# A change to a kernel

A Trainium2 kernel in raw Bass. Each change is traced through the code before it is run; then its result is given, and at the end why.

## The inputs

The reference program's inputs, by name, type and shape:

~~~text
x: float32 [4, 256, 256]
ctx_2048: float32 [4, 256, 256]
L0_ffn_router_weight: float32 [16, 256]
L0_ffn_router_bias: float32 [16]
L0_ffn_gate_up_proj: float32 [16, 256, 512]
L0_ffn_gate_up_proj_bias: float32 [16, 512]
L0_ffn_down_proj: float32 [16, 256, 256]
L0_ffn_down_proj_bias: float32 [16, 256]
~~~

## The kernel

This version passes the check below. Parts that the changes do not touch are left out, as marked.

~~~python
import math
from contextlib import ExitStack
import concourse.bass as bass
from concourse import mybir
F32 = mybir.dt.float32
F32R = mybir.dt.float32r
BF16 = mybir.dt.bfloat16
F16 = mybir.dt.float16
U32 = mybir.dt.uint32
I32 = mybir.dt.int32
ALU = mybir.AluOpType
ACT = mybir.ActivationFunctionType
AX = mybir.AxisListType
P = 128
NEG = -1.0e30
EPS = 1e-5
ALPHA = 1.702
LIMIT = 7.0
TOP_K = 4
WARM_UP = 36
def xattn_moe(nc, x, ctx_in, w_router, b_router, w_gu, b_gu, w_dn, b_dn, score_dram, out):
    B, S, D = x.shape
    E = w_router.shape[0]
    H = 16
    HD = D // H
    PAIRS = H // 2
    T = B * S
    NT = T // P
    TB = S // P
    KD = D // P
    F = w_dn.shape[1]
    FD = F // P
    SC = 1.0 / HD ** 0.5
    ST = 64
    UNITS = 6
    W = KD * 2 * F + FD * D
    NB = T * TOP_K // P + E - 1
    NB_PAD = NB + NB % 2
    XG = 6
    LAST = 3
    NS = NB - LAST
    ST_RING, P_RING = 4, 12
    assert (B, TB, KD, FD, E, P * 8) == (4, 2, 2, 2, 16, T)
    y_dram = nc.dram_tensor("y_rows", (T + P, D + E), F32, kind="Internal").ap()
    acc = [nc.dram_tensor(f"acc_rows{j}", (T + P, D), F32, kind="Internal").ap() for j in range(2)]
    with ExitStack() as es:
        def sb(name, shape, dt=F32):
            return es.enter_context(nc.sbuf_tensor(name, shape, dt))
        def sem(name):
            return es.enter_context(nc.semaphore(name))
        ps = es.enter_context(nc.psum_tensor("ps", [P, 8, 512], F32))
        SCORE, WORK, PVB = (0, 1, 2, 3), (4, 5, 6), 7
        ident = sb("ident", [P, P])
        ident_b = sb("ident_b", [P, P], BF16)
        mask_diag = sb("mask_diag", [P, 4, P], BF16)
        iota_c = sb("iota_c", [P, P])
        tok_id = sb("tok_id", [P, NT])
        pad_id = sb("pad_id", [P, 1])
        row_i = sb("row_i", [P, 1], I32)
        row_e = sb("row_e", [P, 1], I32)
        row_j = sb("row_j", [P, 1], I32)
        row_0 = sb("row_0", [P, 1])
        row_f = sb("row_f", [P, 1])
        row_thr = sb("row_thr", [P, 1])
        expert_of = sb("expert_of", [P, P], F32R)
        before_b = sb("before_b", [P, P], BF16)
        ones_b = sb("ones_b", [P, P], BF16)
        sel_e = sb("sel_e", [P, E], BF16)
        iota_h = sb("iota_h", [P, P], F16)
        zeros = sb("zeros", [P, D + E])
        b_down = sb("b_down", [P, D])
        score_t = sb("score_t", [P, NT // 2, P])
        w_all = sb("w_all", [P, E, W])
        prob = w_all[:, 6:10, :].rearrange("p e (a n) -> p (e a) n", n=512)
        stacks = w_all[:, 10:16, :].rearrange("p e n -> p (e n)")
        half_st = 2 * TB * H * ST
        q_stack = stacks[:, 0:half_st].rearrange("p (a t h c) -> p a t h c", a=2, t=TB, h=H).bitcast(F32R)
        k_stack = stacks[:, half_st:2 * half_st].rearrange("p (a t h c) -> p a t h c", a=2, t=TB, h=H).bitcast(F32R)
        raw_b = w_all[:, 5, 0:2 * F]
        mid_b = w_all[:, 5, 2 * F:4 * F]
        x_tok = sb("x_tok", [P, NT, D])
        ctx_tok = sb("ctx_tok", [P, NT, D])
        y_ext = sb("y_ext", [P, NT, D + E])
        y = y_ext[:, :, 0:D]
        stats = sb("stats", [P, NT, 6])
        mv = sb("mv", [P, NT, 2])
        small = sb("small", [P, TB + 1])
        neg_half = small[:, 0:TB]
        one_f = small[:, TB:TB + 1]
        var_eps = sb("var_eps", [P, 2, NT])
        rstd = sb("rstd", [P, 2, NT])
        q_norm = sb("q_norm", [P, 2, TB, D])
        q_t = sb("q_t", [P, 2, PAIRS, S], F32R)
        k_t = sb("k_t", [P, 2, PAIRS, S], F32R)
        v_aug = sb("v_aug", [P, 2, TB, H, 32])
        neg_max = sb("neg_max", [P, 2, TB, 2, 2, 4])
        max_t = stacks[0:PAIRS, 2 * half_st:E * W - 10 * W].rearrange("p (a h s) -> p a h s", a=2, h=2).bitcast(F32R)
        o_t = sb("o_t", [P, 4, S])
        r_den = sb("r_den", [P, TB, H])
        attn = sb("attn", [P, TB, D])
        y_hi = sb("y_hi", [P, KD, 2, S], F32R)
        y_lo = sb("y_lo", [P, KD, 2, S], F32R)
        wr_sb = w_all[0:E, 4, 0:D]
        br_sb = sb("br_sb", [P, E])
        wr_t = sb("wr_t", [P, KD, 2 * E], F32R)
        bias_w = sb("bias_w", [P, 2 * F], BF16)
        bias_1 = sb("bias_1", [P, 2 * F], BF16)
        logits = sb("logits", [P, NT, E])
        top8 = sb("top8", [P, NT, 8])
        idx8 = sb("idx8", [P, NT, 8], U32)
        idx_f = sb("idx_f", [P, NT, TOP_K])
        logit_d = sb("logit_d", [P, NT, E])
        logit_e = sb("logit_e", [P, NT, E])
        top_s = sb("top_s", [P, NT])
        top_r = sb("top_r", [P, NT])
        onehot = sb("onehot", [P, NT * TOP_K, E])
        picked = sb("picked", [P, NT * TOP_K, E])
        mask = sb("mask", [P, NT, E], BF16)
        mask_rep = sb("mask_rep", [P, NT, E, 8], BF16)
        rank_i = sb("rank_i", [P, NT * TOP_K], I32)
        low_i = sb("low_i", [P, NT * TOP_K], I32)
        high_i = sb("high_i", [P, NT * TOP_K], I32)
        low_f = sb("low_f", [P, NT * TOP_K])
        vblk_f = sb("vblk_f", [P, NT * TOP_K])
        low_hot = stacks[:, 4 * W:4 * W + NT * TOP_K * P // 2].bitcast(F16).rearrange("p (j n) -> p j n", n=P)
        vblk_hot = sb("vblk_hot", [P, NT * TOP_K, P], F16)
# ... lines 127 to 155 left out
        w_late = sem("w_late")
        w_last = sem("w_last")
        v_pads = sem("v_pads")
        consts = sem("consts")
        pool_step = sem("pool_step")
        dve_step = sem("dve_step")
        var_ready = sem("var_ready")
        rstd_ready = sem("rstd_ready")
        small_t = sem("small_t")
        small_done = sem("small_done")
        q_norm_ready = sem("q_norm_ready")
        stack_hi = sem("stack_hi")
        stack_dup = sem("stack_dup")
        stack_lo = sem("stack_lo")
        v_ready = sem("v_ready")
        work_full = sem("work_full")
        work_act = sem("work_act")
        work_dve = sem("work_dve")
        max_rows = [[sem(f"max_rows{p}{h}") for h in range(2)] for p in range(2)]
        st_full = sem("st_full")
        exp_done = sem("exp_done")
        sel_done = sem("sel_done")
        pv_done = sem("pv_done")
        o_evac = sem("o_evac")
        y_ready = sem("y_ready")
        yhi_ready = sem("yhi_ready")
        raw_b_zero = sem("raw_b_zero")
        ffn_consts = sem("ffn_consts")
        tables_ready = sem("tables_ready")
        bias_ready = sem("bias_ready")
        zero_rows = sem("zero_rows")
        x1_ready = sem("x1_ready")
        acc_in = sem("acc_in")
        x1_out_done = [sem(f"x1_out{b}") for b in range(B)]
        b_down_in = sem("b_down_in")
        score_t_full = sem("score_t_full")
        score_t_ready = sem("score_t_ready")
        b_rows_full = sem("b_rows_full")
        b_rows_ready = sem("b_rows_ready")
        topd_ready = sem("topd_ready")
        tope_ready = sem("tope_ready")
        mask_ready = sem("mask_ready")
        mask_rep_ready = sem("mask_rep_ready")
        score_ready = sem("score_ready")
        y_out = sem("y_out")
        rank_full = sem("rank_full")
        count_full = sem("count_full")
        vblk_ready = sem("vblk_ready")
        vblk_hot_ready = sem("vblk_hot_ready")
        low_ready = sem("low_ready")
        dist_ready = sem("dist_ready")
        act_hot_ready = sem("act_hot_ready")
        low_hot_ready = sem("low_hot_ready")
        late_high_ready = sem("late_high_ready")
        live_ready = sem("live_ready")
        place_full = sem("place_full")
        pick_ready = sem("pick_ready")
        slots_full = sem("slots_full")
        slots_t_ready = sem("slots_t_ready")
        slot_full = sem("slot_full")
        slot_tok_ready = sem("slot_tok_ready")
        block_e_ready = sem("block_e_ready")
        x_got = [sem(f"x_got{r}") for r in range(XG)]
        xt_full = sem("xt_full")
        xt_ready = sem("xt_ready")
        gu_done = sem("gu_done")
        g_ready = sem("g_ready")
        u_ready = sem("u_ready")
        sig_ready = sem("sig_ready")
        glu_ready = sem("glu_ready")
        h_ready = sem("h_ready")
        ht_full = sem("ht_full")
        ht_ready = sem("ht_ready")
        dn_done = sem("dn_done")
        o_ready = sem("o_ready")
        added = [sem("added_even"), sem("added_odd")]
        back = [sem(f"back{j}") for j in range(4)]
        sum_ready = sem("sum_ready")
        row_hot_ready = sem("row_hot_ready")
        last_full = sem("last_full")
        out_dma = sem("out_dma")
        def fwait(eng, s, n):
            if not isinstance(n, int) or n > 0:
                eng.wait_ge(s, n)
        def slot(b):
            def of(kind, batch, numbers):
                return [(kind, batch, n) for n in numbers]
            old = b - 1
            if b + 1 < B:
                new = b + 1
                order = [("T", new, (0, 1, 2)), ("V", old, (4,)), ("T", new, (3, 4, 5)), ("V", old, (5,)),
                         ("S", b, (0,)), ("V", old, (6,)), ("T", new, (6,)), ("V", old, (7,)),
                         ("X", new, (0, 1)), ("S", b, (1,)), ("X", new, (2, 3)), ("S", b, (2,)),
                         ("O", old, (0, 1)), ("X", new, (4, 5)), ("T", new, (7,)), ("S", b, (3, 4)),
                         ("X", new, (6, 7)), ("V", b, (0,)), ("M", new, (0,)), ("X", new, (8, 9)),
                         ("V", b, (1,)), ("X", new, (10, 11)), ("S", b, (5,)), ("V", b, (2, 3)),
                         ("M", new, (1,))]
                if b == 0:
                    order.remove(("T", new, (3, 4, 5)))
                    order[1:1] = [("M", b, (1,)), ("T", new, (3, 4, 5))]
                if b == 2:
                    order.append(("Y", 0, (0,)))
            else:
                order = [("S", b, (0,)), ("V", old, (4, 5, 6, 7)), ("Y", 1, (0,)),
                         ("S", b, (1,)), ("O", old, (0, 1)), ("L", 0, (0,)), ("S", b, (2, 3, 4)),
                         ("V", b, (0,)), ("Y", 2, (0,)), ("S", b, (5,)), ("V", b, (1, 2)), ("R", 0, (0,)),
                         ("V", b, (3,)), ("L", 1, (0,)), ("V", b, (4, 5, 6, 7)), ("O", b, (0, 1)), ("R", 1, (0,))]
            return [u for kind, batch, numbers in order if batch >= 0 for u in of(kind, batch, numbers)]
        first = (("T", (0, 1, 2, 3, 4, 5)), ("X", (0, 1)), ("T", (6,)), ("X", (2, 3)), ("T", (7,)),
                 ("X", (4, 5, 6, 7, 8, 9, 10, 11)), ("M", (0,)))
        steps = [(kind, 0, n) for kind, numbers in first for n in numbers]
        for b in range(B):
            steps += [u for u in slot(b) if u not in steps]
        late = [("Y", B - 1, 0), ("L", 2, 0), ("R", 2, 0)]
        PARTS = [(0, NT // 2), (NT // 2, NT - TB), (NT - TB, NT)]
        def t_use(n):
            return (n // 2) % 2, n // 4, n % 2
        def x_use(n):
            half, n = n // 6, n % 6
            if n < 2:
                return 0, n, 4 * half, 4, P
            n -= 2
            return 1, n % 2, 4 * half + 2 * (n // 2), 2, S
        def st_unit(i):
            if i < 4:
                return i % 2, 2 * (i // 2), 2, 0, 0
            return i % 2, 0, 4, 1, P
        uses = [u for u in steps + late if u[0] in "TXMOYLR"]
        slot_of = {u: i for i, u in enumerate(uses)}
        def by_act(n):
            return t_use(n)[2] == 1 or n == 0
        emptied = []
        n_act = n_dve = 0
        for kind, b, n in uses:
            if kind == "T" and by_act(n):
                n_act += 1
                emptied.append((work_act, n_act))
            elif kind == "O" and n == 0:
                emptied.append(None)
            else:
                if kind == "O":
                    n_dve += 1
                    emptied[slot_of[("O", b, 0)]] = (work_dve, n_dve)
                n_dve += 1
                emptied.append((work_dve, n_dve))
        bank_of, before = [], []
        last_use = {}
        free, preamble = WORK + SCORE, None
        for u in steps + late:
            if u[0] == "S" and preamble is None:
                free, preamble = WORK, dict(last_use)
            if u in slot_of:
                bank = min(free, key=lambda k: last_use.get(k, -1))
                bank_of.append(bank)
                before.append(last_use.get(bank))
                last_use[bank] = slot_of[u]
        def work_bank(use):
            return bank_of[slot_of[use]]
        def stack_low(eng, b):
            par = b % 2
            eng.wait_ge(stack_hi, 2 * b + 2)
            eng.wait_ge(q_norm_ready, TB * (b + 1))
            src_q = q_norm[:, par, :, :].rearrange("p t (h d) -> p (t h) d", h=H)
            src_k = ctx_tok[:, TB * b:TB * b + TB, :].rearrange("p t (h d) -> p (t h) d", h=H)
            qs = q_stack[:, par, :, :, :].rearrange("p t h c -> p (t h) c")
            ks = k_stack[:, par, :, :, :].rearrange("p t h c -> p (t h) c")
            eng.tensor_tensor(ks[:, :, 48:64], src_k, ks[:, :, 0:16].bitcast(F32), ALU.subtract
                              ).then_inc(stack_lo, 1)
            eng.tensor_tensor(qs[:, :, 16:32], src_q, qs[:, :, 0:16].bitcast(F32), ALU.subtract
                              ).then_inc(stack_lo, 1)
        def queries_out(eng, b, n):
            t, half, _ = t_use(n)
            u = ("T", b, n)
            eng.wait_ge(work_full, slot_of[u] + 1)
            if b >= 2:
                eng.wait_ge(st_full, 2 * UNITS * (b - 1))
            dst = q_t[:, b % 2, 4 * half:4 * half + 4, t * P:(t + 1) * P]
            src = ps[:, work_bank(u), :].rearrange("p (a q) -> p a q", a=4)
            if by_act(n):
                eng.activation(dst, src, ACT.Copy).then_inc(work_act, 1)
            else:
                eng.tensor_copy(dst, src).then_inc(work_dve, 1)
        def pairs_of(part):
            lo, hi = PARTS[part]
            return range(lo * TOP_K, hi * TOP_K)
        block = es.enter_context(nc.Block())
        @block.sync
        def _(sp):
            def load_weights(e, done):
                sp.dma_start(w_all[:, e, 0:KD * 2 * F].rearrange("p (k n) -> p k n", k=KD),
                             w_gu[e].rearrange("(k p) n -> p k n", p=P)).then_inc(done, 16)
                sp.dma_start(w_all[:, e, KD * 2 * F:W].rearrange("p (k n) -> p k n", k=FD),
                             w_dn[e].rearrange("(k p) n -> p k n", p=P)).then_inc(done, 16)
            for b in range(B):
                sp.dma_start(x_tok[:, TB * b:TB * b + TB, :], x[b].rearrange("(t p) d -> p t d", p=P)
                             ).then_inc(x_in[b], 16)
                if b >= 1:
                    sp.dma_start(ctx_tok[:, TB * b:TB * b + TB, :], ctx_in[b].rearrange("(t p) d -> p t d", p=P)
                                 ).then_inc(ctx_dma[b], 16)
            sp.dma_start(wr_sb[:, :], w_router[:, :]).then_inc(small_in, 16)
            sp.dma_start(br_sb[:, :], b_router.partition_broadcast(P)).then_inc(small_in, 16)
            sp.dma_start(b_down[0:E, :], b_dn[:, :]).then_inc(b_down_in, 16)
            load_weights(0, w_early)
            load_weights(1, w_early)
            for b in range(B):
                for half in range(2):
                    sp.wait_ge(*emptied[slot_of[("M", b, half)]])
                    for s in range(2):
                        sp.dma_start(q_t[64 * s + 32:64 * s + 33, b % 2, 4 * half:4 * half + 4, :].bitcast(F32),
                                     max_t[4 * s:4 * s + 4, b % 2, half, :].bitcast(F32)
                                     ).then_inc(max_rows[b % 2][half], 16)
                    if b == 0 and half == 1:
# ... lines 368 to 388 left out
            def x1_out(b):
                sp.wait_ge(x1_ready, TB * (b + 1))
                sp.dma_start(acc[0][b * S:(b + 1) * S, :].rearrange("(t p) d -> p t d", p=P),
                             x_tok[:, TB * b:TB * b + TB, :]).then_inc(x1_out_done[b], 16)
            def b_rows_out(b):
                sp.wait_ge(b_rows_ready, b + 1)
                sp.dma_start(acc[1][b * S:(b + 1) * S, :].rearrange("(t p) d -> p t d", p=P),
                             x_tok[:, TB * b:TB * b + TB, :]).then_inc(acc_in, 16)
            def y_rows(part):
                lo, hi = PARTS[part]
                sp.wait_ge(y_ready, hi)
                sp.wait_ge(score_ready, part + 1)
                sp.dma_start(y_dram[lo * P:hi * P, :].rearrange("(t p) d -> p t d", p=P),
                             y_ext[:, lo:hi, :]).then_inc(y_out, 16)
# ... lines 403 to 432 left out
        def _(pool):
            done = [0]
            def step(ins):
                done[0] += 1
                ins.then_inc(pool_step, 1)
            def settle():
                pool.wait_ge(pool_step, done[0])
            step(pool.memset(ident[:, :], 0.0))
            settle()
            pool.affine_select(out=ident[:, :], in_=ident[:, :], compare_op=ALU.not_equal, fill=1.0, base=0,
                               pattern=[[-1, P]], channel_multiplier=1).then_inc(consts, 1)
            step(pool.memset(neg_half[:, :], -0.5))
            def rsqrt(b, which):
                pool.wait_ge(var_ready, B * which + b + 1)
                t = slice(TB * b, TB * b + TB)
                pool.tensor_tensor(rstd[:, which, t], var_eps[:, which, t], neg_half[:, :], ALU.pow
                                   ).then_inc(rstd_ready, 1)
            def stack_pads(par):
                for t in range(TB):
                    pool.memset(q_stack[:, par, t, :, 32:48].bitcast(F32), 0.0).then_inc(consts, 1)
                    pool.memset(k_stack[:, par, t, :, 32:48].bitcast(F32), 0.0).then_inc(consts, 1)
                pool.wait_ge(consts, (1, 7)[par] + 2 * TB)
                for t in range(TB):
                    pool.memset(k_stack[:, par, t, :, 32:33].bitcast(F32), 1.0).then_inc(consts, 1)
# ... lines 457 to 473 left out
            def select(u):
                pool.wait_ge(exp_done, u + 1)
                w, n = (S, 2) if u % UNITS < 4 else (P, 4)
                blk = prob[:, u % P_RING, :].rearrange("p (h q) -> p h q", q=w)[:, :, 0:P]
                pool.affine_select(out=blk, in_=blk, compare_op=ALU.is_ge, fill=0.0, base=0,
                                   pattern=[[0, n], [1, P]], channel_multiplier=-1).then_inc(sel_done, 1)
# ... lines 480 to 502 left out
            def counted(part):
                lo, hi = PARTS[part]
                pool.wait_ge(mask_ready, part + 1)
                pool.tensor_copy(mask_rep[:, lo:hi, :, :],
                                 mask[:, lo:hi, :].unsqueeze(3).to_broadcast([P, hi - lo, E, 8])
                                 ).then_inc(mask_rep_ready, 1)
            def hot_blocks(part, pairs):
                pool.wait_ge(vblk_ready, part + 1)
                for j in pairs:
                    pool.tensor_scalar(vblk_hot[:, j, :], iota_h[:, :], vblk_f[:, j:j + 1],
                                       tok_id[:, j // TOP_K:j // TOP_K + 1], ALU.is_equal, ALU.mult
                                       ).then_inc(vblk_hot_ready, 1)
# ... lines 515 to 557 left out
            def gather(i):
                pool.indirect_dma_start(out=xg[:, i % XG, :], out_offset=None, in_=y_dram[:, :],
                                        in_offset=bass.IndirectOffsetOnAxis(ap=slot_tok[:, i:i + 1], axis=0)
                                        ).then_inc(x_got[i % XG], 16)
            def add_rows(i):
                pool.wait_ge(o_ready, i + 1)
                fwait(pool, added[i % 2], 16 * (i // 2))
                pool.indirect_dma_start(out=acc[i % 2][:, :],
                                        out_offset=bass.IndirectOffsetOnAxis(ap=slot_tok[:, i:i + 1], axis=0),
                                        in_=o_sb[:, i % 3, :], in_offset=None, compute_op=ALU.add
                                        ).then_inc(added[i % 2], 16)
# ... lines 569 to 605 left out
            def exp_unit(u):
                act.wait_ge(st_full, u + 1)
                if u >= P_RING:
                    act.wait_ge(pv_done, u // UNITS - 1)
                act.activation(prob[:, u % P_RING, :], ps[:, u % ST_RING, :], ACT.Exp,
                               scale=SC).then_inc(exp_done, 1)
            def output_t(b, s2):
                act.wait_ge(pv_done, 2 * b + s2 + 1)
                if b >= 1:
                    act.wait_ge(work_full, slot_of[("O", b - 1, TB - 1)] + 1)
                act.activation(o_t[:, 2 * s2:2 * s2 + 2, :], ps[:, PVB, :].rearrange("p (g q) -> p g q", g=2),
                               ACT.Copy).then_inc(o_evac, 1)
            def tokens_high(b):
                act.wait_ge(work_full, slot_of[("Y", b, 0)] + 1)
                if b >= 2:
                    act.wait_ge(work_full, slot_of[("L", 0, 0)] + 1)
                act.activation(y_hi[:, :, b % 2, :],
                               ps[:, work_bank(("Y", b, 0)), :].rearrange("p (k s) -> p k s", k=KD), ACT.Copy
                               ).then_inc(yhi_ready, 1)
            def top_exp(part):
                lo, hi = PARTS[part]
                act.wait_ge(topd_ready, part + 1)
                act.activation(logit_e[:, lo:hi, :], logit_d[:, lo:hi, :], ACT.Exp).then_inc(tope_ready, 1)
# ... lines 629 to 647 left out
            def scores_turned(part):
                lo, hi = PARTS[part]
                act.wait_ge(score_t_full, part + 1)
                if part > 0:
                    act.wait_ge(b_rows_full, 2)
                act.activation(score_t[0:E, lo % 4:lo % 4 + hi - lo, :], ps[0:E, PVB, 0:(hi - lo) * P]
                               .rearrange("p (t n) -> p t n", n=P), ACT.Copy).then_inc(score_t_ready, 1)
            def b_rows(b):
                act.wait_ge(b_rows_full, b + 1)
                act.wait_ge(x1_out_done[b], 16)
                act.wait_ge(y_ready, TB * (b + 1))
                act.activation(x_tok[:, TB * b:TB * b + TB, :], ps[:, b % 2, :].rearrange("p (t d) -> p t d", t=TB),
                               ACT.Copy).then_inc(b_rows_ready, 1)
# ... lines 661 to 672 left out
            def spread_lows(part, first):
                spread(low_hot, low_f, part, first, -1.0, one_f[:, :])
            def spread_highs(part, first):
                spread(vblk_hot, vblk_f, part, first, -2.0 * T, tok_id[:, first // TOP_K:first // TOP_K + 1])
# ... lines 677 to 695 left out
            def x_turned(i):
                act.wait_ge(xt_full, i + 1)
                fwait(act, gu_done, i - 2)
                act.activation(x_t[:, i % 3, :, :], ps[:, 2 + i % 2, 0:D].rearrange("p (k n) -> p k n", k=KD),
                               ACT.Copy).then_inc(xt_ready, 1)
            def sigmoid(i):
                act.wait_ge(g_ready, i + 1)
                fwait(act, glu_ready, i - 1)
                act.activation(sig[:, i % 2, :], gate[:, i % 2, :], ACT.Sigmoid, scale=ALPHA).then_inc(sig_ready, 1)
            def h_turned(i):
                act.wait_ge(ht_full, i + 1)
                fwait(act, dn_done, i - 1)
                act.activation(hid_t[:, i % 2, :, :], ps[:, 4 + i % 2, 0:F].rearrange("p (k n) -> p k n", k=FD),
                               ACT.Copy).then_inc(ht_ready, 1)
# ... lines 710 to 731 left out
        def _(dve):
            done = [0]
            def step(ins):
                done[0] += 1
                ins.then_inc(dve_step, 1)
            def settle():
                dve.wait_ge(dve_step, done[0])
            def row_stats(i):
                step(dve.bn_stats(stats[:, i, :], x_tok[:, i, :]))
            def variance(b, which):
                settle()
                for i in range(TB * b, TB * b + TB):
                    step(dve.bn_aggr(mv[:, i, :], stats[:, i, :]))
                settle()
                t = slice(TB * b, TB * b + TB)
                dve.tensor_scalar(var_eps[:, which, t], mv[:, t, 1], EPS, None, ALU.add).then_inc(var_ready, 1)
            def normalise(dst, i, which):
                return dve.tensor_scalar(dst, x_tok[:, i, :], mv[:, i, 0:1], rstd[:, which, i:i + 1],
                                         ALU.subtract, ALU.mult)
            def tokens(b):
                dve.wait_ge(rstd_ready, B + b + 1)
                dve.wait_ge(v_ready, TB * (b + 1))
                for i in range(TB * b, TB * b + TB):
                    normalise(y[:, i, :], i, 1).then_inc(y_ready, 1)
            def queries(b):
                dve.wait_ge(rstd_ready, b + 1)
                if b >= 2:
                    dve.wait_ge(stack_lo, 2 * b - 2)
                for t in range(TB):
                    normalise(q_norm[:, b % 2, t, :], TB * b + t, 0).then_inc(q_norm_ready, 1)
# ... lines 762 to 770 left out
            def max_rows_t(b, half):
                u = ("M", b, half)
                dve.wait_ge(work_full, slot_of[u] + 1)
                if b >= 2:
                    dve.wait_ge(max_rows[b % 2][half], 32 * (b // 2))
                dve.tensor_copy(max_t[:, b % 2, half, :], ps[0:PAIRS, work_bank(u), 0:S]).then_inc(work_dve, 1)
# ... lines 777 to 798 left out
            def tokens_low(b):
                u = ("Y", b, 0)
                dve.wait_ge(yhi_ready, b + 1)
                dve.tensor_tensor(y_lo[:, :, b % 2, :], ps[:, work_bank(u), :].rearrange("p (k s) -> p k s", k=KD),
                                  y_hi[:, :, b % 2, :].bitcast(F32), ALU.subtract).then_inc(work_dve, 1)
# ... lines 804 to 853 left out
            def router_top(part):
                lo, hi = PARTS[part]
                m = hi - lo
                t = slice(lo, hi)
                tk = slice(lo * TOP_K, hi * TOP_K)
                settle()
                dve.tensor_tensor(logit_d[:, t, :], logits[:, t, :], top8[:, t, 0:1].to_broadcast([P, m, E]),
                                  ALU.subtract).then_inc(topd_ready, 1)
                for i in range(lo, hi):
                    step(dve.max_index(idx8[:, i, :], top8[:, i, :], logits[:, i, :]))
                settle()
                step(dve.tensor_copy(idx_f[:, t, :], idx8[:, t, 0:TOP_K]))
                settle()
                step(dve.tensor_tensor(onehot[:, tk, :], iota_c[:, 0:E].unsqueeze(1).to_broadcast([P, m * TOP_K, E]),
                                       idx_f[:, t, :].rearrange("p t k -> p (t k)").unsqueeze(2)
                                       .to_broadcast([P, m * TOP_K, E]), ALU.is_equal))
                settle()
                dve.tensor_reduce(mask[:, t, :], onehot[:, tk, :].rearrange("p (t k) e -> p t e k", k=TOP_K),
                                  AX.X, ALU.max).then_inc(mask_ready, 1)
            def router_scores(part):
                lo, hi = PARTS[part]
                m = hi - lo
                t = slice(lo, hi)
                dve.wait_ge(tope_ready, part + 1)
                dve.wait_ge(mask_ready, part + 1)
                step(dve.tensor_tensor(logit_d[:, t, :], logit_e[:, t, :], mask[:, t, :], ALU.mult))
                settle()
                step(dve.tensor_reduce(top_s[:, t], logit_d[:, t, :], AX.X, ALU.add))
                settle()
                step(dve.reciprocal(top_r[:, t], top_s[:, t]))
                settle()
                dve.tensor_tensor(y_ext[:, t, D:D + E], logit_d[:, t, :],
                                  top_r[:, t].unsqueeze(2).to_broadcast([P, m, E]), ALU.mult).then_inc(score_ready, 1)
            def places(part):
                lo, hi = PARTS[part]
                m = hi - lo
                t = slice(lo, hi)
                tk = slice(lo * TOP_K, hi * TOP_K)
                u = ("R", part, 0)
                dve.wait_ge(work_full, slot_of[u] + 1)
                settle()
                ranks = ps[:, work_bank(u), 0:m * E].rearrange("p (t e) -> p t e", e=E)
                dve.tensor_tensor(picked[:, tk, :].rearrange("p (t k) e -> p t k e", k=TOP_K),
                                  onehot[:, tk, :].rearrange("p (t k) e -> p t k e", k=TOP_K),
                                  ranks.unsqueeze(2).to_broadcast([P, m, TOP_K, E]), ALU.mult).then_inc(work_dve, 1)
                dve.wait_ge(*emptied[slot_of[u]])
                step(dve.tensor_reduce(rank_i[:, tk], picked[:, tk, :], AX.X, ALU.max))
                settle()
                step(dve.tensor_scalar(high_i[:, tk], rank_i[:, tk], 7, None, ALU.logical_shift_right))
                step(dve.tensor_scalar(low_i[:, tk], rank_i[:, tk], P - 1, None, ALU.bitwise_and))
                settle()
                dve.scalar_tensor_tensor(vblk_f[:, tk], idx_f[:, t, :].rearrange("p t k -> p (t k)"), 8.0,
                                         high_i[:, tk], ALU.mult, ALU.add).then_inc(vblk_ready, 1)
                dve.tensor_copy(low_f[:, tk], low_i[:, tk]).then_inc(low_ready, 1)
            def hot_lows(part, pairs):
                dve.wait_ge(low_ready, part + 1)
                if part == 0:
                    dve.wait_ge(work_full, slot_of[("T", B - 1, 7)] + 1)
                n = len(pairs)
                dve.tensor_tensor(low_hot[:, pairs.start:pairs.stop, :], iota_h[:, :].unsqueeze(1).to_broadcast([P, n, P]),
                                  low_f[:, pairs.start:pairs.stop].unsqueeze(2).to_broadcast([P, n, P]), ALU.is_equal
                                  ).then_inc(low_hot_ready, 1)
            def hot_highs(part, pairs):
                dve.wait_ge(vblk_ready, part + 1)
                for j in pairs:
                    dve.tensor_scalar(vblk_hot[:, j, :], iota_h[:, :], vblk_f[:, j:j + 1],
                                      tok_id[:, j // TOP_K:j // TOP_K + 1], ALU.is_equal, ALU.mult
                                      ).then_inc(late_high_ready, 1)
            def live_blocks():
                dve.wait_ge(count_full, 1)
                step(dve.tensor_scalar(live_f[:, :], ps[:, 3, 0:1], row_thr[:, :], None, ALU.is_gt))
                settle()
                dve.tensor_copy(live_b[:, :], live_f[:, :]).then_inc(live_ready, 1)
            def picks():
                dve.wait_ge(place_full, 1)
                settle()
                step(dve.tensor_copy(row_0[:, :], ps[:, 3, 8:9]))
                settle()
                dve.tensor_scalar(pick[:, :], iota_c[:, 0:NB_PAD], row_0[:, :], live_f[:, :], ALU.is_equal, ALU.mult
                                  ).then_inc(pick_ready, 1)
            def slot_tokens():
                dve.wait_ge(slot_full, 1)
                step(dve.tensor_scalar(pad_f[:, :], ps[:, 3, 0:NB_PAD], 0.5, pad_id[:, :], ALU.is_lt, ALU.mult))
                settle()
                dve.scalar_tensor_tensor(slot_tok[:, :], ps[:, 3, 0:NB_PAD], -1.0, pad_f[:, :], ALU.add, ALU.add
                                         ).then_inc(slot_tok_ready, 1)
                dve.tensor_copy(block_e[:, :], ps[:, 3, 64:64 + NB_PAD]).then_inc(block_e_ready, 1)
            dve.wait_ge(x_in[0], 16)
            row_stats(0)
            row_stats(1)
            variance(0, 0)
            for b in range(1, B):
                dve.wait_ge(x_in[b], 16)
                for t in range(TB):
                    row_stats(TB * b + t)
                if b == 1:
                    queries(0)
                    stack_low(dve, 0)
            for b in range(1, B):
                variance(b, 0)
            for kind, b, n in steps:
                if kind == "T" and t_use(n)[2] == 0:
                    if not by_act(n):
                        queries_out(dve, b, n)
                    if b == 0 and n == 2:
                        queries(1)
                    if b == 2 and n == 4:
                        bias_high()
                    if b == 3 and n == 4:
                        bias_low()
                elif kind == "X":
                    row_max(b, n)
                    if b >= 2 and n == 5:
                        x1_rows(b - 2)
                    if b >= 2 and n == 7:
                        variance(b - 2, 1)
                elif kind == "M":
                    max_rows_t(b, n)
                    if b == 0 and n == 1:
                        small_weights()
                        block_tables()
                elif kind == "O" and n == TB - 1:
                    attn_out(b)
                    if b >= 2:
                        x1_rows(b)
                        variance(b, 1)
                elif kind == "S":
                    if n == 2 and b + 2 < B:
                        queries(b + 2)
                    if n == 5 and 1 <= b < B - 1:
                        tokens(b - 1)
                elif kind == "Y":
                    tokens_low(b)
                elif kind == "L":
                    router_logit(b)
                    if b == 0:
                        tokens(B - 2)
                    router_top(b)
                    if b == 1:
                        router_scores(0)
                elif kind == "R":
                    places(b)
            tokens(B - 1)
            router_scores(1)
            hot_lows(0, pairs_of(0)[8:16])
            tokens_low(B - 1)
            hot_lows(1, pairs_of(1)[4:8])
            router_logit(2)
            router_top(2)
            places(2)
            hot_lows(2, pairs_of(2))
            hot_highs(2, pairs_of(2)[0:4])
            live_blocks()
            router_scores(2)
            picks()
            slot_tokens()
            def gate_out(i):
                dve.wait_ge(gu_done, i + 1)
                fwait(dve, glu_ready, i - 1)
                dve.tensor_scalar(gate[:, i % 2, :], ps[:, i % 2, 0:2 * F:2], LIMIT, None, ALU.min
                                  ).then_inc(g_ready, 1)
            def up_out(i):
                fwait(dve, h_ready, i - 1)
                dve.tensor_scalar(up[:, i % 2, :], ps[:, i % 2, 1:2 * F:2], LIMIT, -LIMIT, ALU.min, ALU.max
                                  ).then_inc(u_ready, 1)
            def gated(i):
                dve.wait_ge(sig_ready, i + 1)
                fwait(dve, h_ready, i - 1)
                dve.tensor_tensor(glu[:, i % 2, :], gate[:, i % 2, :], sig[:, i % 2, :], ALU.mult
                                  ).then_inc(glu_ready, 1)
            def hidden(i):
                dve.wait_ge(u_ready, i + 1)
                dve.wait_ge(glu_ready, i + 1)
                fwait(dve, ht_full, i - 1)
                dve.scalar_tensor_tensor(hid[:, i % 2, :], up[:, i % 2, :], 1.0, glu[:, i % 2, :], ALU.add, ALU.mult
                                         ).then_inc(h_ready, 1)
            def last_rows():
                dve.wait_ge(slots_full, 1)
                dve.wait_ge(slot_tok_ready, 1)
                step(dve.tensor_copy(last_tok[:, :], slot_tok[:, NS:NB]))
                settle()
            def row_hots(k):
                for n in (2 * k, 2 * k + 1):
                    dve.tensor_scalar(row_hot[:, n // NT, n % NT, :], iota_c[:, :], float(n % NT * P),
                                      last_tok[:, n // NT:n // NT + 1], ALU.add, ALU.is_equal).then_inc(row_hot_ready, 1)
            HOTS = LAST * NT // 2
            for i in range(NB):
                gate_out(i)
                up_out(i)
                gated(i)
                hidden(i)
                if i == NS - HOTS - 1:
                    last_rows()
                if NS - HOTS <= i < NS:
                    row_hots(i - (NS - HOTS))
            for j in range(4):
                dve.wait_ge(back[j], 32)
                step(dve.tensor_tensor(parts[0][:, 2 * j:2 * j + 2, :], parts[0][:, 2 * j:2 * j + 2, :],
                                       parts[1][:, 2 * j:2 * j + 2, :], ALU.add))
            settle()
            for j in range(4):
                dve.wait_ge(last_full, j + 1)
                dve.tensor_tensor(parts[0][:, 2 * j:2 * j + 2, :], parts[0][:, 2 * j:2 * j + 2, :],
                                  ps[:, (2, 3, 1, 0)[j], :].rearrange("p (t d) -> p t d", t=TB), ALU.add
                                  ).then_inc(sum_ready, 1)
        @block.tensor
        def _(pe):
            def claim(use):
                i = slot_of[use]
                if before[i] is not None:
                    pe.wait_ge(*emptied[before[i]])
                return work_bank(use)
            def stacks_t(b, n):
                if n == 0:
                    pe.wait_ge(consts, (7, 13)[b % 2])
                    pe.wait_ge(stack_lo, 2 * b + 2)
                    pe.wait_ge(stack_dup, 2 * b + 2)
                t, half, which = t_use(n)
                bank = claim(("T", b, n))
                src = (q_stack, k_stack)[which]
                for j in range(4):
                    pair = 4 * half + j
                    tr = pe.transpose(ps[:, bank, j * P:(j + 1) * P],
                                      src[:, b % 2, t, 2 * pair:2 * pair + 2, :].bitcast(F32)
                                      .rearrange("p h c -> p (h c)"), ident[:, :])
                tr.then_inc(work_full, 1)
            def row_scores(b, n):
                if n % 2 == 1:
                    return
                banks = [claim(("X", b, n + v)) for v in range(2)]
                t, _, p0, np_, keys = x_use(n)
                if n % 6 == 0:
                    for m in range(4):
                        pe.wait_ge(*emptied[slot_of[("T", b, 4 * (n // 6) + m)]])
                if n == 0:
                    pe.wait_ge(consts, 15)
                for j in range(np_):
                    for s in range(2):
                        rows = slice(64 * s, 64 * s + 64)
                        pe.matmul(ps[:, banks[s], j * keys:(j + 1) * keys],
                                  q_t[rows, b % 2, p0 + j, t * P:(t + 1) * P],
                                  k_t[rows, b % 2, p0 + j, 0:keys], start=(j == 0), stop=True,
                                  skip_group_check=True)
                for s in range(2):
                    diag = ps[:, banks[s], :].rearrange("p (a k) -> p a k", k=keys)[:, :, keys - P:keys]
                    pe.matmul(diag, ident_b[:, :], mask_diag[:, 0:np_, :], start=False, stop=True,
                              skip_group_check=True).then_inc(work_full, 1)
            def maxima_t(b, half):
                bank = claim(("M", b, half))
                pe.wait_ge(*emptied[slot_of[("X", b, 6 * half + 5)]])
                for t in range(TB):
                    tr = pe.transpose(ps[0:PAIRS, bank, t * P:(t + 1) * P],
                                      neg_max[:, b % 2, t, half, :, :].rearrange("p s a -> p (s a)"), ident[:, :])
                tr.then_inc(work_full, 1)
            def scores(b, n):
# ... lines 1109 to 1150 left out
            def output(b, t):
                bank = claim(("O", b, t))
                pe.wait_ge(o_evac, 2 * (b + 1))
                for g in range(4):
                    tr = pe.transpose(ps[:, bank, g * P:(g + 1) * P], o_t[:, g, t * P:(t + 1) * P], ident[:, :])
                tr.then_inc(work_full, 1)
            def tokens_t(b):
                bank = claim(("Y", b, 0))
                pe.wait_ge(y_ready, TB * (b + 1))
                for k in range(KD):
                    for t in range(TB):
                        tr = pe.transpose(ps[:, bank, (TB * k + t) * P:(TB * k + t + 1) * P],
                                          y[:, TB * b + t, k * P:(k + 1) * P], ident[:, :])
                tr.then_inc(work_full, 1)
            def router_logits(part):
# ... lines 1166 to 1178 left out
                pe.wait_ge(mask_ready, part + 1)
                if part == 0:
                    pe.wait_ge(ffn_consts, 7)
                mm = pe.matmul(ps[:, bank, 0:(hi - lo) * E], before_b[:, :], mask[:, lo:hi, :].rearrange("p t e -> p (t e)"),
                               start=True, stop=True, skip_group_check=True)
                for t in range(hi - 1):
                    at = max(t + 1, lo)
                    mm = pe.matmul(ps[:, bank, (at - lo) * E:(hi - lo) * E].rearrange("p (t e) -> p t e", e=E), ones_b[:, :],
                                   mask[:, t, :].unsqueeze(1).to_broadcast([P, hi - at, E]),
                                   start=False, stop=True, skip_group_check=True)
                mm.then_inc(work_full, 1)
            def counts():
                pe.wait_ge(mask_rep_ready, len(PARTS))
                pe.wait_ge(exp_done, 2 * UNITS * B)
                for t in range(NT):
                    mm = pe.matmul(ps[:, 3, 0:1], mask_rep[:, t, :, :].rearrange("p e j -> p (e j)"), ones_b[:, 0:1],
                                   start=(t == 0), stop=(t == NT - 1))
                mm.then_inc(count_full, 1)
            def places():
                pe.wait_ge(live_ready, 1)
                pe.matmul(ps[:, 3, 8:9], before_b[:, :], live_b[:, :], start=True, stop=True).then_inc(place_full, 1)
            def slots(part):
                if part == 0:
                    pe.wait_ge(vblk_hot_ready, NT // 2 * TOP_K)
                pe.wait_ge(act_hot_ready, (2, 5, 6)[part])
                pe.wait_ge(low_hot_ready, part + 1)
                if part == len(PARTS) - 1:
                    pe.wait_ge(late_high_ready, 4)
                if part == 0:
                    pe.wait_ge(exp_done, 2 * UNITS * B)
                for j in pairs_of(part):
                    mm = pe.matmul(ps[:, 2, 0:P], vblk_hot[:, j, :], low_hot[:, j, :], start=(j == 0),
                                   stop=(j == NT * TOP_K - 1))
                if part == len(PARTS) - 1:
                    mm.then_inc(slots_full, 1)
            def block_slots():
                pe.wait_ge(pick_ready, 1)
                pe.wait_ge(tables_ready, 1)
                pe.matmul(ps[:, 3, 64:64 + NB_PAD], expert_of[:, :], pick[:, :], start=True, stop=True,
                          skip_group_check=True)
                pe.wait_ge(slots_t_ready, 1)
                pe.matmul(ps[:, 3, 0:NB_PAD], slots_t[:, :], pick[:, :], start=True, stop=True,
                          skip_group_check=True).then_inc(slot_full, 1)
            pe.wait_ge(consts, 1)
            for _ in range(WARM_UP):
                pe.transpose(ps[:, SCORE[0], 0:P], ident[:, :], ident[:, :])
            pe.wait_ge(small_in, 32)
            for k in range(KD):
                tr = pe.transpose(ps[:, 7, k * E:(k + 1) * E], wr_sb[:, k * P:(k + 1) * P], ident[0:E, 0:E])
            tr.then_inc(small_t, 1)
            for kind, b, n in steps:
                if kind == "T":
                    stacks_t(b, n)
                elif kind == "X":
                    row_scores(b, n)
                elif kind == "M":
                    maxima_t(b, n)
                elif kind == "S":
                    scores(b, n)
                elif kind == "V":
                    weigh(b, n)
                elif kind == "O":
                    output(b, n)
                elif kind == "Y":
                    tokens_t(b)
                elif kind == "L":
                    router_logits(b)
                elif kind == "R":
                    ranks(b)
            def scores_t(part):
                lo, hi = PARTS[part]
                pe.wait_ge(score_ready, part + 1)
                if part == 0:
                    pe.wait_ge(o_evac, 2 * B)
                else:
                    pe.wait_ge(score_t_ready, part)
                for t in range(lo, hi):
                    tr = pe.transpose(ps[0:E, PVB, (t - lo) * P:(t - lo + 1) * P], y_ext[:, t, D:D + E], ident[:, :])
                tr.then_inc(score_t_full, 1)
            def down_rows(b):
                pe.wait_ge(score_t_ready, max(b, 1))
                if b == 0:
                    pe.wait_ge(b_down_in, 16)
                    pe.wait_ge(exp_done, 2 * UNITS * B)
                if b >= 2:
                    pe.wait_ge(b_rows_ready, b - 1)
                for t in range(TB):
                    mm = pe.matmul(ps[:, b % 2, t * D:(t + 1) * D], score_t[0:E, (TB * b + t) % 4, :], b_down[0:E, :],
                                   start=(t == 0), stop=True, skip_group_check=True)
                mm.then_inc(b_rows_full, 1)
            scores_t(0)
            down_rows(0)
            down_rows(1)
            tokens_t(B - 1)
            scores_t(1)
            router_logits(2)
            down_rows(2)
            ranks(2)
            counts()
            slots(0)
            slots(1)
            places()
            slots(2)
            block_slots()
            scores_t(2)
            down_rows(3)
            def x_turn(i):
                pe.wait_ge(x_got[i % XG], 16 * (i // XG + 1))
                fwait(pe, xt_ready, i - 1)
                for k in range(KD):
                    tr = pe.transpose(ps[:, 2 + i % 2, k * P:(k + 1) * P], xg[:, i % XG, k * P:(k + 1) * P], ident[:, :])
                tr.then_inc(xt_full, 1)
            def gate_up(i):
                if i == 0:
                    pe.wait_ge(bias_ready, 1)
                    pe.wait_ge(w_early, 6 * 32)
                if i == 6:
                    pe.wait_ge(w_mid, 4 * 32)
                if i == 10:
                    pe.wait_ge(w_late, 4 * 32)
                if i == 14:
                    pe.wait_ge(w_last, 2 * 32)
                e = pe.value_load(block_e[0:1, i:i + 1], min_val=0, max_val=E - 1)
                if i < 2:
                    pe.wait_ge(b_rows_ready, B - 1 + i)
                fwait(pe, u_ready, i - 1)
                o = ps[:, i % 2, :]
                pe.matmul(o, sel_e[:, bass.ds(e, 1)].to_broadcast([P, P]), bias_w[:, :],
                          start=True, stop=False)
                pe.wait_ge(xt_ready, i + 1)
                for k in range(KD):
                    mm = pe.matmul(o, x_t[:, i % 3, k, :],
                                   w_all[:, bass.ds(e, 1), k * 2 * F:(k + 1) * 2 * F].rearrange("p a n -> p (a n)"),
                                   start=False, stop=(k == KD - 1))
                mm.then_inc(gu_done, 1)
            def h_turn(i):
                pe.wait_ge(h_ready, i + 1)
                fwait(pe, ht_ready, i - 1)
                for f in range(FD):
                    tr = pe.transpose(ps[:, 4 + i % 2, f * P:(f + 1) * P], hid[:, i % 2, f * P:(f + 1) * P], ident[:, :])
                tr.then_inc(ht_full, 1)
            def down(i):
                e = pe.value_load(block_e[0:1, i:i + 1], min_val=0, max_val=E - 1)
                fwait(pe, o_ready, i - 1)
                o = ps[:, 6 + i % 2, 0:D]
                pe.wait_ge(ht_ready, i + 1)
                for f in range(FD):
                    at = KD * 2 * F + f * D
                    mm = pe.matmul(o, hid_t[:, i % 2, f, :],
                                   w_all[:, bass.ds(e, 1), at:at + D].rearrange("p a n -> p (a n)"),
                                   start=(f == 0), stop=(f == FD - 1))
                mm.then_inc(dn_done, 1)
            def last_sum(i):
                k = i - NS
                pe.wait_ge(o_ready, i + 1)
                if k == 0:
                    pe.wait_ge(row_hot_ready, LAST * NT)
                    pe.wait_ge(xt_ready, NB)
                    pe.wait_ge(u_ready, NB)
                for t in range(NT):
                    mm = pe.matmul(ps[:, (2, 3, 1, 0)[t // TB], (t % TB) * D:(t % TB + 1) * D],
                                   row_hot[:, k, t, :].bitcast(F32), o_sb[:, i % 3, :],
                                   start=(k == 0 and t % TB == 0), stop=(k == LAST - 1), skip_group_check=True)
                    if k == LAST - 1 and t % TB == 1:
                        mm.then_inc(last_full, 1)
            pe.wait_ge(block_e_ready, 1)
            x_turn(0)
            x_turn(1)
            for i in range(NB + 2):
                if i < NB:
                    gate_up(i)
                if i >= 2:
                    down(i - 2)
                if 1 <= i <= NB:
                    h_turn(i - 1)
                if i + 2 < NB:
                    x_turn(i + 2)
                if i == NB:
                    last_sum(NS)
            for i in range(NS + 1, NB):
                last_sum(i)
_INS = ['x', 'ctx_2048', 'L0_ffn_router_weight', 'L0_ffn_router_bias', 'L0_ffn_gate_up_proj',
        'L0_ffn_gate_up_proj_bias', 'L0_ffn_down_proj', 'L0_ffn_down_proj_bias']
def kernel(**inputs):
    import numpy as _np
    import concourse.bacc as _bacc
    from concourse import mybir as _mybir
    from concourse.bass_utils import run_bass_kernel_spmd as _run
    nc = _bacc.Bacc("TRN2", target_bir_lowering=False, num_devices=1)
    arrays, args = {}, []
    for name in _INS:
        a = _np.ascontiguousarray(inputs[name])
        arrays[f"in_{name}_dram"] = a
        args.append(nc.dram_tensor(f"in_{name}_dram", a.shape, _mybir.dt.from_np(a.dtype), kind="ExternalInput").ap())
    tokens = args[0].shape[0] * args[0].shape[1]
    scores = nc.dram_tensor("scores_dram", (args[2].shape[0], tokens), _mybir.dt.float32, kind="Internal").ap()
    out = nc.dram_tensor("out_0_dram", args[0].shape, _mybir.dt.float32, kind="ExternalOutput").ap()
    xattn_moe(nc, *args, scores, out)
    r = _run(nc, [arrays], core_ids=[0])
    return r.results[0]["out_0_dram"]
~~~

## The check

Each version is built for the chip and then run in the instruction-level simulator with its race detector on. The run must end, and the outputs must be finite and agree with the reference within bounds. A version can fail by a data race, a semaphore race, a deadlock, NaN or inf, wrong values, a read of memory that it has not written, or a refusal by the build. The simulator fills memory that was never written with NaN and refuses most reads of bytes that still belong to an earlier tile.

## Change 1, to the kernel above

~~~diff
--- before.py
+++ after.py
@@ -18,6 +18,7 @@
 LIMIT = 7.0
 TOP_K = 4
 WARM_UP = 36
+COVER = 8
 def xattn_moe(nc, x, ctx_in, w_router, b_router, w_gu, b_gu, w_dn, b_dn, score_dram, out):
     B, S, D = x.shape
     E = w_router.shape[0]
@@ -258,8 +259,8 @@
             else:
                 order = [("S", b, (0,)), ("V", old, (4, 5, 6, 7)), ("Y", 1, (0,)),
                          ("S", b, (1,)), ("O", old, (0, 1)), ("L", 0, (0,)), ("S", b, (2, 3, 4)),
-                         ("V", b, (0,)), ("Y", 2, (0,)), ("S", b, (5,)), ("V", b, (1, 2)), ("R", 0, (0,)),
-                         ("V", b, (3,)), ("L", 1, (0,)), ("V", b, (4, 5, 6, 7)), ("O", b, (0, 1)), ("R", 1, (0,))]
+                         ("V", b, (0,)), ("Y", 2, (0,)), ("S", b, (5,)), ("R", 0, (0,)),
+                         ("V", b, (1, 2)), ("L", 1, (0,)), ("V", b, (3,)), ("V", b, (4, 5, 6, 7)), ("R", 1, (0,)), ("O", b, (0, 1))]
             return [u for kind, batch, numbers in order if batch >= 0 for u in of(kind, batch, numbers)]
         first = (("T", (0, 1, 2, 3, 4, 5)), ("X", (0, 1)), ("T", (6,)), ("X", (2, 3)), ("T", (7,)),
                  ("X", (4, 5, 6, 7, 8, 9, 10, 11)), ("M", (0,)))
@@ -989,12 +990,12 @@
                     if b == 0:
                         tokens(B - 2)
                     router_top(b)
-                    if b == 1:
-                        router_scores(0)
                 elif kind == "R":
                     places(b)
+                    if b == 0:
+                        router_scores(0)
+            router_scores(1)
             tokens(B - 1)
-            router_scores(1)
             hot_lows(0, pairs_of(0)[8:16])
             tokens_low(B - 1)
             hot_lows(1, pairs_of(1)[4:8])
@@ -1281,7 +1282,11 @@
             slots(2)
             block_slots()
             scores_t(2)
+            for _ in range(COVER // 2):
+                pe.transpose(ps[:, 2, 0:P], ident[:, :], ident[:, :])
             down_rows(3)
+            for _ in range(COVER):
+                pe.transpose(ps[:, 2, 0:P], ident[:, :], ident[:, :])
             def x_turn(i):
                 pe.wait_ge(x_got[i % XG], 16 * (i // XG + 1))
                 fwait(pe, xt_ready, i - 1)
~~~

### Trace

1. The hunks in order.
 - `COVER = 8` is a new Python constant.
 - `slot(3)`: `R 0` moves before `V 1,2`, `L 1` before `V 3`, and `R 1` before `O 0,1`. This touches `steps`, `slot_of`, `emptied`, `bank_of` and `before`.
 - DVE loop: `router_scores(0)` moves from `L 1` to `R 0`; after the loop `router_scores(1)` precedes `tokens(B - 1)`.
 - PE tail: 4 transposes go before `down_rows(3)` and 8 after it, all into `ps[:, 2, 0:P]`.

2. Is any unit lost or repeated? V of batch 3 is listed as 0; 1,2; 3; 4..7. S is 0; 1; 2,3,4; 5. Y 1,2, L 0,1, R 0,1 and O 0,1 each appear once, with Y 3, L 2, R 2 in `late`. The set is intact.

3. Banks: `bank = min(free, key=...)` over WORK gives a least-recently-used rotation. Let O(2,0), O(2,1), L0 hold a, b, c. The new sequence is Y2 a, R0 b, L1 c, R1 a, O(3,0) b, O(3,1) c, Y3 a, L2 b, R2 c. The old one put O(3,0) on a, O(3,1) on b and R1 on c. `claim` waits on `emptied[before[i]]`, so R1 waits for Y2's `work_dve` and O(3,0) waits for R0's. Both precede it in the DVE walk.

4. Do the `work_dve` counts still match? They are numbered over `uses`, built from the same `steps`, and DVE walks `steps`. `places` increments once at R, while O stays adjacent, so `emptied[slot_of[("O", b, 0)]] = (work_dve, n_dve)` takes n+1 and O 1 takes n+2. The body of `attn_out` is left out, but its place in the walk follows this numbering. The tables regenerate consistently.

5. Can R0 on PE stall before V1? It waits for `mask_ready` 1 and `ffn_consts` 7. Mask 1 comes from `router_top(0)` at L0, earlier on DVE. V3 already stood behind R0, so only V1 and V2 are newly blocked; `pv_done` targets such as `2 * b + s2 + 1` mark halves of four V units. `weigh` is left out, so the exact unit of the increment is unseen; no printed producer of R0's inputs waits on V1 or V2.

6. Can R1 before O deadlock? PE R1 waits for `mask_ready` 2, set by `router_top(1)` at DVE's L1. DVE reaches L1 after `places(0)` and `router_scores(0)`, neither needing O of batch 3. DVE then runs `places(1)`, waiting for R1's `work_full`, before `attn_out(3)`, the same order as PE. O needs `o_evac` 8 from ACT, fed by V3 and V7, which precede R1. No cycle is visible.

7. `router_scores(0)` at R0 waits for `tope_ready` 1. `top_exp(0)` needs only `topd_ready` 1 from L0. It overwrites `logit_d[:, 0:4, :]`, which ACT reads, but the same wait covers that. The ACT step loop is among the left-out lines, so its exact position is not shown. Part 1 later writes rows 4:6 only.

8. `router_scores(1)` before `tokens(3)` needs `tope_ready` 2. Could ACT reach `top_exp(1)` only after something needing `tokens(3)`? `tokens_high(3)` does need it, through Y3's `y_ready` 8. Y3 is a late unit, whereas `topd_ready` 2 arises at L1 inside the loop. The printed lines show no reversal, but the ACT order is unseen; this remains open. The data are disjoint: scores go to columns D:D+E of tiles 4:6, tokens to columns 0:D of tiles 6:8. `y_rows(1)` waits for both counts, and `scores_t(1)` waits for `score_ready` 2.

9. `settle()` after the move: `done[0]` counts in trace order on one engine. `places(1)` reads `onehot` and `idx_f` directly after `router_top(1)`; both were stepped and settled there, and `places` settles again.

10. New PE writes to bank 2. Its contents are the slots accumulation `ps[:, 2, 0:P]`. `block_slots` executes `pe.wait_ge(slots_t_ready, 1)` before the added loops, so the turned copy must have been made. Score reads of bank 2 were drained by `exp_done` 48 in `slots(0)`. `b_rows` reads banks 0 and 1, DVE reads bank 3, `scores_turned` reads bank 7. The writes collide with none of these.

11. Next user: `x_turn(0)` overwrites bank 2 from the same PE queue, and the PSUM page of the Trainium skill states that matmuls start and complete in program order. ACT reads only after `xt_full`, incremented by `x_turn`. `ident` is fp32 and written, and the fp32 output has the warm-up's form. No accumulation is open in bank 2; `down_rows(3)` accumulates in bank 1, and the later `last_sum` begins with `start`. The flags there stay harmless.

12. Later fixed banks 4 to 6 in the FFN: the L2 and R2 reads precede `slot_tok_ready` through `places(2)`, so the gathered x and hence `h_turn` follow them.

13. Weighing: no printed line yields a race or bad value. The open possibility is a hang through the unseen ACT order in step 8. The riskiest new access is the bank 2 overwrite, closed by `pe.wait_ge(slots_t_ready, 1)`. The forecast is a pass.

Verdict before the run: it passes the check (chance of passing: 82 in 100).

### Result

The version passed the check. It also gave the right result on a Trainium2 chip.

## Why change 1 passed

A near version failed with a data race:

~~~text
PsumBankConflict: PSUM bank conflict (core 0): DVE READ(ps) and the earlier PE WRITE(ps) both use PSUM bank 3, partitions 0-31, and nothing orders them: the earlier instruction is PE instruction #773 and engine DVE is only synchronized with PE instructions through #767.
Prior Instruction I-4520 :  PE Matmult out=[dt.float32@ps_set+1664:[[4096, 128], [1, 128]]] in=[dt.float32@ident_set:[[128, 128], [1, 128]], dt.float32@ident_set:[[128, 128], [1, 128]]] start_tensor_calc=True stop_tensor_calc=True is_transpose=True tile_size=(128, 128) tile_position=(0, 0) 
[cut]
~~~

From that version to this one:

~~~diff
--- before.py
+++ after.py
@@ -260,6 +260,6 @@
                 order = [("S", b, (0,)), ("V", old, (4, 5, 6, 7)), ("Y", 1, (0,)),
                          ("S", b, (1,)), ("O", old, (0, 1)), ("L", 0, (0,)), ("S", b, (2, 3, 4)),
-                         ("V", b, (0,)), ("Y", 2, (0,)), ("S", b, (5,)), ("V", b, (1, 2)), ("R", 0, (0,)),
-                         ("V", b, (3,)), ("L", 1, (0,)), ("V", b, (4, 5, 6, 7)), ("O", b, (0, 1)), ("R", 1, (0,))]
+                         ("V", b, (0,)), ("Y", 2, (0,)), ("S", b, (5,)), ("R", 0, (0,)),
+                         ("V", b, (1, 2)), ("L", 1, (0,)), ("V", b, (3,)), ("V", b, (4, 5, 6, 7)), ("R", 1, (0,)), ("O", b, (0, 1))]
             return [u for kind, batch, numbers in order if batch >= 0 for u in of(kind, batch, numbers)]
         first = (("T", (0, 1, 2, 3, 4, 5)), ("X", (0, 1)), ("T", (6,)), ("X", (2, 3)), ("T", (7,)),
@@ -991,10 +991,10 @@
                         tokens(B - 2)
                     router_top(b)
-                    if b == 1:
-                        router_scores(0)
                 elif kind == "R":
                     places(b)
+                    if b == 0:
+                        router_scores(0)
+            router_scores(1)
             tokens(B - 1)
-            router_scores(1)
             hot_lows(0, pairs_of(0)[8:16])
             tokens_low(B - 1)
@@ -1284,8 +1284,8 @@
             scores_t(2)
             for _ in range(COVER // 2):
-                pe.transpose(ps[:, 3, P:2 * P], ident[:, :], ident[:, :])
+                pe.transpose(ps[:, 2, 0:P], ident[:, :], ident[:, :])
             down_rows(3)
             for _ in range(COVER):
-                pe.transpose(ps[:, 7, 0:P], ident[:, :], ident[:, :])
+                pe.transpose(ps[:, 2, 0:P], ident[:, :], ident[:, :])
             def x_turn(i):
                 pe.wait_ge(x_got[i % XG], 16 * (i // XG + 1))
~~~

The easiest place to break was the cover transposes, which write a PSUM bank only to keep PE busy. The near version sent the first four to `ps[:, 3, P:2 * P]`. Its message names a PE transpose of `ident` at offset 1664 = 3·512 + 128, which is that line. The DVE read of bank 3 is cut off; likely it is one in `slot_tokens`, which waits only for `slot_full`. The fillers follow `slot_full` on PE, so nothing orders them with that read; the message says DVE is synchronized through #767 while the write is #773.

Separate columns did not help. With NB = 47 and NB_PAD = 48, `slot_tokens` reads columns 0 to 47 and 64 to 111, while the filler writes 128 to 255. The deciding rule, in the message and on the PSUM page of the Trainium skill, is by bank and 32-partition quadrant.

This version aims all twelve fillers at `ps[:, 2, 0:P]`. The `slots` result there must be copied before `pe.wait_ge(slots_t_ready, 1)` passes in `block_slots`, earlier on PE; score reads ended at `exp_done` 48. Nothing printed reads bank 2 again until ACT's `x_turned`, after `xt_full`. The reordered units have their banks and counts rebuilt from `steps`.

The trace in hindsight. The forecast was right. Step 10 decided it: bank 2 had been emptied before the fillers, while "DVE reads bank 3" names the bank on which the near version failed. Step 11 adds that `x_turn(0)` follows on the same PE queue. Recounted: `exp_done` 48, `y_ready` 8, `o_evac` 8, twelve fillers, and the bank rotation of step 3 all hold.

The lines that increment `slots_t_ready` are left out, so step 10 rests on what that semaphore means. Steps 5, 6 and 8 rest partly on left-out lines (`weigh`, ACT's loop). The runs settle step 8's open hang: the simulator run ended, and the chip run gave the right result.

To carry over. When filler PE instructions are added that write PSUM, check that every other engine's reads and writes of the whole bank, in the quadrants they write, are ordered against them, for example before them on PE by a wait, or after them by that engine's wait for the increment of a later PE matmul or transpose, as `x_turned` waits for `xt_full`; unused columns of a bank that another engine may still be reading or writing are not free.
